# A change to a kernel

A Trainium2 kernel in raw Bass. Each change is traced through the code before it is run; then its result is given, and at the end why.

## The inputs

From the reference program:

~~~python
kernel_name = 'mk_gnn_preln_d4_gnn_r32_34ef06'
~~~

The reference program's inputs, by name, type and shape:

~~~text
x: float32 [3125, 256]
src: int32 [53125]
dst: int32 [53125]
edge_attr_4: float32 [53125, 4]
edge_attr_64: float32 [53125, 64]
L0_gnn_gamma: float32 [256]
L0_gnn_beta: float32 [256]
L0_gnn_W1: float32 [256, 256]
L0_gnn_a_src1: float32 [4, 64]
L0_gnn_a_dst1: float32 [4, 64]
L0_gnn_b1: float32 [256]
L0_gnn_W2: float32 [256, 256]
L0_gnn_a_src2: float32 [8, 32]
L0_gnn_a_dst2: float32 [8, 32]
L0_gnn_b2: float32 [256]
L0_gnn_Wu: float32 [512, 256]
L0_gnn_bu: float32 [256]
L1_gnn_mlp_w: float32 [5, 512, 256]
L1_gnn_mlp_b: float32 [5, 256]
L1_gnn_ew1: float32 [5, 1, 128]
L1_gnn_ew2: float32 [5, 3, 128]
L1_gnn_bn_g: float32 [5, 256]
L1_gnn_bn_b: float32 [5, 256]
L2_gnn_W: float32 [256, 256]
L2_gnn_b: float32 [256]
L3_gnn_W1: float32 [256, 576]
L3_gnn_b1: float32 [256]
L3_gnn_W2: float32 [256, 256]
L3_gnn_b2: float32 [256]
L3_gnn_W_ih: float32 [768, 256]
L3_gnn_b_ih: float32 [768]
L3_gnn_W_hh: float32 [768, 256]
L3_gnn_b_hh: float32 [768]
~~~

## The kernel

This version passes the check below. Parts that the changes do not touch are left out, as marked.

~~~python
from contextlib import ExitStack
import numpy as np
import concourse.bass as bass
from concourse import mybir
F32 = mybir.dt.float32
F16 = mybir.dt.float16
BF16 = mybir.dt.bfloat16
I32 = mybir.dt.int32
U32 = mybir.dt.uint32
ALU = mybir.AluOpType
ACT = mybir.ActivationFunctionType
AX = mybir.AxisListType
ET = mybir.EngineType
P = 128
N = 3125
NT = -(-N // P)
NP = NT * P
D = 256
E = 53125
CH = -(-E // P)
EP = CH * P
U = 4
GR = 128
NB = 4
S = GR * NB
GROUPS = S // U
CHX = CH + U
SL = 440
assert SL >= CH + NT - 1 and S >= CH + NT - 1 + NT * (U - 1) - (U - 1) and GROUPS % 4 == 0
# ... lines 30 to 36 stand in the diff
CT = GROUPS * CS
ROUNDS = GROUPS // 4
AT = 256
HALVES = 512
CARRY, AT_BITS = 512, 3
WIDE = 4 * CS * WD
# ... lines 43 to 49 stand in the diff
HW = 16
HD = 512
HEAD = HD // HW + 1
SUMS = HW * HEAD
ROW = SUMS + 4
HALF = ROW // 2
PLAN_CHUNKS = 34
ED = 64
PADSRC, PADDST = NP - 1, 4095
# ... lines 59 to 70 left out
PIECES = (0, 1) + tuple(range(PT, NT + 1, PT))
LAG = 3
LO = 2048.0
FEAT, FEAT_LO = NP - 64, NP - 32
# ... lines 75 to 79 left out
class Order:
    def __init__(self, engine, semaphore):
        self.engine, self.semaphore, self.base, self.n = engine, semaphore, 0, 0
    def did(self, instruction):
        instruction.then_inc(self.semaphore, 1)
        self.n += 1
        return self.n
    def need(self, n):
        self.engine.wait_ge(self.semaphore, self.base + n)
    def link(self, instruction):
        self.need(self.did(instruction))
    def skip(self, n):
        self.engine.nop().then_inc(self.semaphore, n)
        self.n += n
        return self.n
    def begin(self, per, first=0):
        self.start, self.per = self.base + self.n - first * per, per
    def enter(self, i):
        self.base, self.n = self.start + i * self.per, 0
    def leave(self, rounds):
        assert self.n == self.per, (self.n, self.per)
        self.base, self.n = self.start + rounds * self.per, 0
# ... lines 102 to 107 left out
def read_registers(nc, table, at, count, engine, top):
    _, values = nc.values_load_multi_w_load_instructions(
        table[0:1, bass.ds(at, count)], engines=[engine], min_val=0, max_val=top,
        skip_runtime_bounds_check_because="the table is clamped to this range when it is made")
    return values
def program(nc, a, out):
    top = ExitStack()
    with top:
# ... lines 116 to 127 left out
        def is_first(j):
            return isinstance(j, int) and j == 0
# ... lines 130 to 143 left out
        group_table = sb("group_table", [1, GROUPS], I32)
# ... lines 145 to 151 left out
        dinv_dram, dinv_out = dram("dinv_dram", [NP], F32), sem("dinv_out", True)
# ... lines 153 to 159 left out
        waits_passed = sem("waits_passed", True)
# ... lines 161 to 183 left out
        attr4_step = sb("attr4_step", [P, S, 4], F32, early)
# ... lines 185 to 190 left out
        count_dram = dram("count_dram", [NP, PITCH], F16)
# ... lines 192 to 196 left out
        with ExitStack() as ctx:
# ... lines 198 to 200 left out
            with nc.Block() as block:
                @block.sync
                def _(sp):
                    for rows, name, there in ((dst_raw, "dst", dst_in), (src_raw, "src", raw_in)):
                        sp.dma_start(rows[:], a[name][0:EP].rearrange("(b p e) -> p b e", b=KB, p=KP)).then_inc(there, 16)
                    sp.dma_start(next_raw[:].unsqueeze(2), a["dst"][P:P + EP].rearrange("(b p e) -> p b e", b=KB, p=KP)[:, :, 0:1]).then_inc(heads_in, 16)
# ... lines 207 to 226 left out
        def norm_vector(dve, name, source):
            order, var_ready, root_ready, scales_ready = (sem(name + x) for x in ("_order", "_var_ready", "_root_ready", "_scales_ready"))
# ... lines 229 to 269 left out
        def apply_tiles(source, target, ready):
            for t in range(NT):
                nc.scalar.activation(target[:, t, :], source[:, t, :], ACT.Relu, bias=shift[:, t:t + 1], scale=rstd[:, t:t + 1]).then_inc(ready, 1)
        with_acc = top.enter_context(ExitStack())
        acc = sb("acc", [P, NT, ROW], F32, with_acc)
# ... lines 275 to 281 left out
        with ExitStack() as ctx:
# ... lines 283 to 321 left out
            heads = acc[:, 16, 0:CH]
# ... lines 323 to 364 left out
            with nc.Block() as block:
                @block.gpsimd
                def _(pool):
# ... lines 368 to 370 left out
                    nc.gpsimd.iota(step_no_i, pattern=[[1, CT]], base=0, channel_multiplier=0).then_inc(iotas_made, 1)
                    nc.gpsimd.iota(iota_key_i[:], pattern=[[1, NT], [NT, WD]], base=0, channel_multiplier=0).then_inc(iotas_made, 1)
# ... lines 373 to 377 left out
                    for b in range(NB):
                        for rows, name in ((srcrow[:, b, :], "src"), (dstrow[:, b, :], "dst"),
                                           (attrrow[:, b].rearrange("p e c -> p (e c)"), "attr4")):
                            table = a[name].rearrange("(c e) -> c e", c=CHX) if name != "attr4" else \
# ... lines 382 to 470 left out
                def _(dve):
# ... lines 472 to 569 left out
                    flat = [KP, KB, P]
# ... lines 571 to 621 left out
                    flat = [GR, NB, P]
# ... lines 623 to 643 left out
                def _(act):
# ... lines 645 to 656 left out
                    for n in range(6):
                        at = slice(n % 2 * (CT // 2), (n % 2 + 1) * (CT // 2))
                        act.wait_ge(turned_ready, n + 1)
                        nc.scalar.copy((key_step, lo_step, window)[n // 2][:, at], turned[n % 4][0:(P, P, 1)[n // 2], 0:CT // 2]).then_inc(key_taken, 1)
        with ExitStack() as ctx:
# ... lines 662 to 768 left out
            with nc.Block() as block:
                @block.scalar
                def _(act):
                    for t in range(NT):
                        if t >= 2:
                            act.wait_ge(zT_ps, t - 1)
                        nc.scalar.activation(zs[:, t % 2, :], h0[:, t, :], ACT.Identity, bias=shift[:, t:t + 1],
                                             scale=rstd[:, t:t + 1]).then_inc(z_ready, 1)
# ... lines 777 to 797 left out
                def _(dve):
# ... lines 799 to 802 left out
                    for t in range(NT):
# ... lines 804 to 806 left out
                        own = acc[:, t, 0:SUMS].rearrange("p (h c) -> p h c", h=HW)
# ... lines 808 to 814 left out
                def _(sp):
                    sp.dma_start(dinv_dram.rearrange("(t p) -> p t", p=P), dinv[:]).then_inc(dinv_out, 16)
                    for t in range(NT):
                        sp.wait_ge(score_out, t + 1)
                        sp.dma_start(att_dram[t * P:(t + 1) * P, :], acc[:, t, :]).then_inc(rows_out, 16)
# ... lines 820 to 822 left out
        def rounds(engine, work):
            for k in range(4):
                work(k, k, 0)
            with engine.Fori(1, GROUPS // 4 - 1) as i:
                for k in range(4):
                    work(i * 4 + k, k, i)
            for k in range(4):
                work(GROUPS - 4 + k, k, GROUPS // 4 - 1)
        def within(j, ahead):
            return not isinstance(j, int) or j + ahead < GROUPS
        with ExitStack() as ctx:
# ... lines 834 to 836 left out
            with ExitStack() as inner:
                idx = [sb(f"idx{r}", [P, U], I32, inner) for r in range(4)]
                rows = [sb(f"rows{r}", [P, U, ROW], F32, inner) for r in range(4)]
# ... lines 840 to 851 left out
                taken = x_sb[:].bitcast(F16)
# ... lines 853 to 855 left out
                best = sb("best", [P, HW], F32, inner)
                fall = [sb(f"fall{q}", [P, HW], F32, inner) for q in range(2)]
                scale = [sb(f"scale{q}", [P, HW], F32, inner) for q in range(2)]
                p_out = ps("p_out", [P, 2, 512], F32, inner)
                counts = ps("counts", [P, CS * AT], F32, inner)
# ... lines 861 to 864 left out
                p_node = ps("p_node", [P, 512], F32, inner)
                p_top = p_node[:, 0:U * (HW + 1)].rearrange("p (u h) -> p u h", u=U)
                p_tab = p_node[:, P:P + 2 * U * HW].rearrange("p (u h) -> p u h", u=U)
# ... lines 868 to 878 stand in the diff
                    return rows[r][:, :, 0:SUMS].rearrange("p u (h c) -> p u h c", h=HW)[:, :, :, HEAD - 1]
                with nc.Block() as block:
                    @block.sync
                    def _(sp):
                        def work(g, k, i):
                            q = k % 2
                            if not (isinstance(g, int) and g < 2):
                                sp.wait_ge(run_ready, g - 1)
                                sp.wait_ge(hotT_ready, g - 1)
                                sp.nop().then_inc(waits_passed, 1)
                            for u in range(U):
                                sp.dma_start(pen[q][u * HW:(u + 1) * HW, :],
                                             pen_dram[bass.ds(g * (U * P) + u * P, P)].partition_broadcast(HW)).then_inc(rep_in[q], 16)
# ... lines 892 to 916 stand in the diff
                        def indices(g, r):
                            nc.scalar.copy(idx[r][:], src_step[:, bass.ds(g * U, U)]).then_inc(idx_ready, 1)
                        def take_scores(g, r, i):
                            act.wait_ge(rows_in[r], i * 64 + 64)
                            if not (isinstance(g, int) and g == 0):
                                act.wait_ge(turned_in, g)
# ... lines 923 to 929 stand in the diff
                                m = nc.scalar.activation(away[:, u, :], iota_row[:], ACT.Abs, bias=column(dl_step, g * U + u), scale=-1.0)
                            m.then_inc(away_ready, 1)
                            act.wait_ge(away_ready, g + 1)
                            nc.scalar.activation(hot[r][:], away[:], ACT.Relu, bias=1.0, scale=-1.0).then_inc(hot_ready, 1)
                        def node_hot(g, q, n):
                            act.wait_ge(rep_in[q], n * 80 + 80)
                            if not is_first(g):
                                act.wait_ge(tab_ready, g)
                            nc.scalar.activation(apart[:], dl_rep[q][:], ACT.Abs, bias=pidx[:, 0:1], scale=-1.0).then_inc(apart_ready, 1)
                            act.wait_ge(apart_ready, g + 1)
# ... lines 940 to 945 stand in the diff
                        def evacuate(b, n, r):
                            act.wait_ge(counted, n)
# ... lines 948 to 954 stand in the diff
                                           ).then_inc(evacuated, 1)
                        def work(j, k, i):
                            act.wait_ge(arg_ready, j + 1)
                            nc.scalar.activation(slots(k), zz[:], ACT.Exp).then_inc(weight_ready, 1)
                            if within(j, 2):
                                take_scores(j + 2, *after(k, i, 2))
                            if within(j, 1):
                                r, n = after(k, i, 1)
                                node_hot(j + 1, r % 2, n * 2 + r // 2)
                            if within(j, 2):
                                edge_hot(j + 2, (k + 2) % 4)
                            if within(j, 4):
                                indices(j + 4, k)
                            if within(j, 1):
                                rescale(j + 1, (k + 1) % 2)
                            evacuate(j, j + 1, i if k == 0 else None)
                            if isinstance(j, int) and j == 3:
                                act.wait_ge(blank_ready, 2)
                                act.dma_start(rec_dram[0:SL * P, :].rearrange("(p n r) c -> p n (r c)", p=P, r=BLANK),
                                              blank[:].rearrange("p r c -> p (r c)").unsqueeze(1).broadcast_to([P, SL // BLANK, BLANK * REC])
                                              ).then_inc(blank_out, 16)
# ... lines 976 to 983 left out
                        rounds(act, work)
                    @block.gpsimd
                    def _(pool):
                        def gather(r, u):
# ... lines 988 to 1001 stand in the diff
                            for u in range(U):
# ... lines 1003 to 1009 stand in the diff
                        def turn(g):
                            pe.wait_ge(scores_ready, g + 1)
                            if not is_first(g):
                                pe.wait_ge(rhs_ready, g)
                            pe.nop().then_inc(waits_passed, 1)
                            nc.tensor.transpose(p_in, scores[:], ident[:]).then_inc(turned_in, 1)
                        def turn_back(g):
                            pe.wait_ge(run_ready, g + 1)
                            if not is_first(g):
# ... lines 1019 to 1021 left out
                        def node_tops(g, r):
                            pe.wait_ge(rhs_ready, g + 1)
                            pe.wait_ge(hot_ready, g + 1)
                            if not is_first(g):
                                pe.wait_ge(arg_ready, g)
# ... lines 1027 to 1029 left out
                        def look_up(g, tile):
                            pe.wait_ge(hotT_ready, g + 1)
                            pe.wait_ge(hi_ready, g + 1)
                            if not is_first(g):
                                pe.wait_ge(arg_ready, g)
# ... lines 1035 to 1037 left out
                            m.then_inc(tab_ready, 1)
                        def add_up(j, k, u):
                            pe.wait_ge(msg_ready, j * U + u + 1)
                            if u == 0 and not is_first(j):
                                pe.wait_ge(added, j)
# ... lines 1043 to 1050 stand in the diff
                            if not is_first(j):
                                pe.wait_ge(evacuated, j)
                            for v in range(CS * AT // HALVES):
                                nc.tensor.matmul(counts[:, v * HALVES:(v + 1) * HALVES], ident16[:], nothing[:], start=True, stop=False,
                                                 skip_group_check=True)
                        def carry(at):
                            nc.tensor.matmul(counts[:, 0:WC].rearrange("p (k d) -> p k d", d=WD), ident16[:], taken[:, :, bass.ds(at, WD)],
# ... lines 1058 to 1061 left out
                        def work(j, k, tiles):
# ... lines 1063 to 1066 left out
                            (word,) = read_registers(nc, step_word, j, 1, ET.PE, 2 ** 24 - 1)
# ... lines 1068 to 1073 left out
                            pe.wait_ge(hots_ready, j + 1)
                            for v in range(CS):
                                m = count(q, v, at_word(word, v))
                            m.then_inc(counted, 1)
# ... lines 1078 to 1096 left out
                        def body(i, last):
                            tiles = read_registers(nc, group_table, i * 4 + 1, 3 if last else 4, ET.PE, NT - 1)
                            for k in range(4):
                                work(i * 4 + k, k, tiles)
                        pe.wait_ge(empty_ready, 1)
# ... lines 1102 to 1104 left out
                        look_up(0, read_registers(nc, group_table, 0, 1, ET.PE, NT - 1)[0])
                        turn(1)
                        body(0, False)
                        with pe.Fori(1, GROUPS // 4 - 1) as i:
                            body(i, False)
                        body(GROUPS // 4 - 1, True)
                    @block.vector
                    def _(dve):
# ... lines 1113 to 1115 left out
                        own_slots = acc[:, :, 0:SUMS].rearrange("p t (h c) -> p t h c", h=HW)[:, :, :, HEAD - 1]
                        o.link(TT(hi, own_slots, lo, ALU.add))
                        o.did(nc.vector.memset(own_slots, 1.0))
                        o.did(nc.vector.memset(acc[:, :, SUMS:], 0.0))
# ... lines 1120 to 1127 stand in the diff
                            nc.vector.tensor_tensor_scan(run[:], pen[q][:], p_in, -BIG, ALU.add, ALU.max).then_inc(run_ready, 1)
                        def run_ends(g):
                            grp = bass.ds(g * U, U)
                            dve.wait_ge(run_turned, g + 1)
                            TS(rhs[:, :, HW], last_step[:, grp], PRESENT, None, ALU.mult)
                            TT(rhs[:, :, 0:HW], p_run, last_step[:, grp].unsqueeze(2).broadcast_to([P, U, HW]), ALU.mult).then_inc(rhs_ready, 1)
# ... lines 1134 to 1136 left out
                        def node_max():
                            return TT(found[:], p_top[:, :, 0:HW], absent[:].unsqueeze(2).broadcast_to([P, U, HW]), ALU.add)
                        def group_max():
                            return nc.vector.tensor_reduce(best[:], found[:].rearrange("p u h -> p h u"), AX.X, ALU.max)
                        def with_own(tile):
                            return TT(best[:], best[:], flat(tab[:, bass.ds(tile, 1), 0:HW]), ALU.add)
# ... lines 1143 to 1146 left out
                        def falls(g, q, tile):
                            TT(fall[q][:], flat(tab[:, bass.ds(tile, 1), HW:]), best[:], ALU.subtract).then_inc(fall_ready, 1)
                        def new_top(g, tile):
                            dve.wait_ge(fall_ready, g + 1)
                            TT(flat(tab[:, bass.ds(tile, 1), HW:]), best[:], best[:], ALU.max).then_inc(hi_ready, 1)
                        def count_hots(g, q, first, last):
                            for v in range(first, last):
                                TS(lo_hot[q][:, v, :], iota_bf[:], column(lo_step, g * CS + v), None, ALU.is_equal)
                                one = TS(key_hot[q][:, v, :], iota_key[:], column(key_step, g * CS + v), None, ALU.is_equal)
                            if last == CS:
                                one.then_inc(hots_ready, 1)
                        def edge_places(k, i):
                            if k == 0:
                                return TS(own_tile[:], src_tile[:], column(iota_row, i), None, ALU.is_equal)
                            if k == 1:
                                return nc.vector.tensor_tensor_scan(run_place[:], own_tile[:], own_tile[:], column(offset, i), ALU.add, ALU.max)
                            if k == 2:
                                return TT(run_place[:], run_place[:], own_tile[:], ALU.mult)
                            return TT(place_sum[:], place_sum[:], run_place[:], ALU.add)
                        def weigh(j, k, u):
# ... lines 1167 to 1200 stand in the diff
                            weigh(j, k, 0)
                            if not ahead:
                                for u in range(1, U):
# ... lines 1204 to 1215 stand in the diff
                            o.need(n)
                            n = o.did(with_own(tile_after))
# ... lines 1218 to 1233 stand in the diff
                        tile = read_registers(nc, group_table, 0, 1, ET.DVE, NT - 1)[0]
                        run_up(0, 0, 0)
                        run_ends(0)
                        o.link(no_edge(0))
                        o.link(node_max())
                        o.link(group_max())
# ... lines 1240 to 1243 left out
                        new_top(0, tile)
                        count_hots(0, 0, 0, CS)
                        run_up(1, 1, 0)
# ... lines 1247 to 1264 stand in the diff
            with ExitStack() as inner:
                den = sb("den", [P, NT, HW], F32, inner)
                val = sb("val", [P, 5, HD], F32, inner)
# ... lines 1268 to 1285 left out
                with nc.Block() as block:
# ... lines 1287 to 1362 left out
                    def _(pe):
# ... lines 1364 to 1390 left out
                        for part, n in ((p_val[0], 4), (p_val[1], 2)):
                            first = 0 if n == 4 else 2 * D
# ... lines 1393 to 1399 left out
        with ExitStack() as ctx:
# ... lines 1401 to 1465 left out
            (turned, rest_ready, high_ready, low_ready, sums, low_out, agg_ready, news, new_ready, chunk_used, scales_ready,
             var_ready, root_ready, bn_order, scaled, w_loaded, new_taken, top_loaded) = (sem("l_" + x) for x in (
# ... lines 1468 to 1474 left out
            def load_chunk(sp, l, i, q):
                sp.wait_ge(chunk_used, l * NC + i * 2 + q + 1)
                sp.nop().then_inc(waits_passed, 1)
# ... lines 1478 to 1511 left out
            with nc.Block() as block:
# ... lines 1513 to 1549 left out
                def _(pe):
                    pe.nop().then_inc(chunk_used, 2)
                    with pe.Fori(0, LAYERS) as l:
                        pe.wait_ge(w_loaded, l * 16)
                        for t in range(NT + LAG):
                            if t < NT:
                                if t in PIECES:
                                    pe.wait_ge(scaled, l * (len(PIECES) - 1) + PIECES.index(t) + 1)
# ... lines 1558 to 1580 left out
                def _(act):
                    act.nop().then_inc(new_ready, 2)
                    def take_new(l, c):
                        act.wait_ge(news, l * (2 * NC) + c * 2 + 2)
                        for m in range(2):
                            act.wait_ge(new_taken, l * (2 * NC) + c * 2 + m + 3)
                            act.nop().then_inc(waits_passed, 1)
                            nc.scalar.activation(hT[:, m, bass.ds(c * W, W)], node_sum[m][:], ACT.Relu,
                                                 bias=bn_tab[:, bass.ds(l, 1), 0, m]).then_inc(new_ready, 1)
                    def norm_piece(piece):
                        own = slice(PIECES[piece] * P, min(PIECES[piece + 1] * P, FEAT))
                        for m in range(2):
                            r = nc.scalar.activation(hT[:, m, own], hT[:, m, own], ACT.Relu, bias=bn_rs[:, 2, m:m + 1],
                                                     scale=bn_rs[:, 1, m:m + 1])
# ... lines 1595 to 1683 left out
        with ExitStack() as ctx:
# ... lines 1685 to 1690 left out
            rows = [sb(f"g_rows{q}", [P, NP], F16, ctx) for q in range(2)]
# ... lines 1692 to 1771 left out
            with nc.Block() as block:
# ... lines 1773 to 1793 left out
                def _(pe):
                    def work(t, q, i):
                        pe.wait_ge(rowsT_in[q], i * 16 + 16)
                        pe.wait_ge(x_added, t + 1)
                        for k in range(NT):
                            m = nc.tensor.matmul(p_conv[q % 2][:].rearrange("p n d -> p (n d)"), rowsT[q][:, k, :],
                                                 hw_parts[:, k].rearrange("p n d -> p (n d)"), start=(k == 0), stop=(k == NT - 1))
                        m.then_inc(conv_ready, 1)
# ... lines 1802 to 1804 left out
                def _(act):
# ... lines 1806 to 1814 left out
                    def work(t, q, i):
                        count_row(t + 1, (q + 1) % 2, i * 2 + (q + 1) // 2)
                        low_sums(t, q, i)
# ... lines 1818 to 1821 left out
                def _(dve):
                    dve.nop().then_inc(x_added, 2)
                    o = Order(dve, g_order)
                    def finish(t, q):
# ... lines 1826 to 1832 left out
                        own = x_sb[:, bass.ds(t, 1), :].rearrange("p o d -> p (o d)")
                        nc.vector.scalar_tensor_tensor(own, sum_sb[q][:], inv_deg[q][:, 0:1], own, ALU.mult, ALU.add).then_inc(x_added, 1)
                    def work(t, q, i):
                        o.enter(t)
                        finish(t, q % 2)
# ... lines 1838 to 1842 left out
        with ExitStack() as ctx:
# ... lines 1844 to 1850 left out
            with ExitStack() as inner:
                row_parts = sb("row_parts", [P, NT, 3, D], BF16, inner)
                attr_w = sb("attr_w", [P, D], F32, inner)
                with ExitStack() as inmost:
# ... lines 1855 to 1860 left out
                    applied, turned, taken, products, row_ready, col_ready, col_out, w_zero, high_ready, rest_ready, mid_ready = (
                        sem("m_" + x) for x in ("applied", "turned", "taken", "products", "row_ready", "col_ready", "col_out", "w_zero",
                                                "high_ready", "rest_ready", "mid_ready"))
                    with nc.Block() as block:
# ... lines 1865 to 1915 left out
                        def _(dve):
# ... lines 1917 to 1921 left out
                            for t in range(NT + 2):
# ... lines 1923 to 1927 left out
                                if 1 <= t <= NT:
                                    dve.wait_ge(high_ready, t)
                                    own = row_f[:, (t - 1) % 4, :]
# ... lines 1931 to 1961 left out
                with nc.Block() as block:
# ... lines 1963 to 1981 left out
                    def _(pool):
                        def gather(g, q):
                            pool.wait_ge(idx_ready, g + 3)
                            pool.wait_ge(pre_added, g + 1)
                            pool.nop().then_inc(waits_passed, 1)
                            for u in range(4):
                                nc.gpsimd.indirect_dma_start(
                                    col_rows[q][:, u, :], None, col_dram,
                                    bass.IndirectOffsetOnAxis(ap=idx[q][:, u:u + 1].bitcast(U32), axis=0)).then_inc(rows_in[q], 16)
# ... lines 1991 to 1995 left out
                    def _(pe):
# ... lines 1997 to 2007 left out
                        def products(g, q, i, tiles):
                            pe.wait_ge(turned_sb, g + 1)
                            pe.wait_ge(pre_added, g + 1)
                            for v in range(2):
                                for half in range(2):
                                    own = slice(half * ED, (half + 1) * ED)
# ... lines 2014 to 2124 left out
                        def work(g, q, i, tiles, slot, n):
                            choose(g + 2, q, i + 1, slot, n)
                            sum_parts(g + 1, 1 - q, i + q)
                            add_sums(g, q, tiles)
# ... lines 2129 to 2158 left out
            stored = sem("stored")
# ... lines 2160 to 2177 left out
                    def store(t, q, i):
                        pool.wait_ge(rows_ready, t + 1)
                        pool.nop().then_inc(waits_passed, 1)
                        pool.dma_start(out[bass.ds(t * P, P), :], x_sb[:, bass.ds(t, 1), :].rearrange("p o d -> p (o d)")).then_inc(stored, 16)
# ... lines 2182 to 2195 left out
                    def work(t, q, i):
                        if not (isinstance(t, int) and t == NT - 1):
                            pe.wait_ge(copies, t + 1)
                            turn(t + 1, 1 - q)
                        pe.wait_ge(slot_ready, t + 1)
                        pe.wait_ge(rz_ready, t)
                        pe.wait_ge(tanh_in, t)
                        for k in range(2):
                            nc.tensor.matmul(p_rz[q][:], hslot[q][:, k, :], wh[:, k, 0:2 * D], start=(k == 0), stop=False)
                        for k in range(2):
                            nc.tensor.matmul(p_n[q][:, D:], hslot[q][:, k, :], wh[:, k, 2 * D:], start=(k == 0), stop=(k == 1))
                        pe.wait_ge(copies, t + 2)
                        for k in range(2):
                            nc.tensor.matmul(p_rz[q][:], aggT[q][:, k, :], wi[:, k, 0:2 * D], start=False, stop=(k == 1))
                        for k in range(2):
                            r = nc.tensor.matmul(p_n[q][:, 0:D], aggT[q][:, k, :], wi[:, k, 2 * D:], start=(k == 0), stop=(k == 1))
                        r.then_inc(gates_ps, 1)
# ... lines 2213 to 2222 left out
                    def work(t, q, i):
                        left = NT - t if isinstance(t, int) else NT
                        if left > 1:
                            take_sums(t + 1, 1 - q)
                        act.wait_ge(rz_ready, t + 2)
                        nc.scalar.activation(gates[q][:], gates[q][:], ACT.Sigmoid).then_inc(rz_done, 1)
                        if left > 2:
                            take_state(t + 2, q)
                        act.wait_ge(tanh_in, t + 2)
                        nc.scalar.activation(cand[q][:, 0:D], cand[q][:, 0:D], ACT.Tanh).then_inc(tanh_done, 1)
# ... lines 2233 to 2244 left out
                    def work(t, q, i):
                        o.enter(t)
                        left = NT - t if isinstance(t, int) else NT
                        if left > 2:
                            dve.wait_ge(turns, t + 1)
                            copy_sums(t + 2, q)
                        o.did(STT(gates[q][:], b2[:, 0:2 * D], column(degsrc, t), bh[:, 0:2 * D], ALU.mult, ALU.add))
                        o.did(STT(cand[q][:, 0:D], b2[:, 2 * D:], column(degsrc, t), bi[:, 2 * D:], ALU.mult, ALU.add))
                        dve.wait_ge(gates_ps, t + 2)
                        o.need(o.n)
                        TT(gates[q][:], p_rz[q][:], gates[q][:], ALU.add).then_inc(rz_ready, 1)
                        TT(cand[q][:, 0:D], p_n[q][:, 0:D], cand[q][:, 0:D], ALU.add)
                        o.link(TT(cand[q][:, D:], p_n[q][:, D:], bh[:, 2 * D:], ALU.add))
                        dve.wait_ge(rz_done, t + 1)
                        o.link(TT(cand[q][:, D:], cand[q][:, D:], gates[q][:, 0:D], ALU.mult))
                        TT(cand[q][:, 0:D], cand[q][:, 0:D], cand[q][:, D:], ALU.add).then_inc(tanh_in, 1)
                        dve.wait_ge(tanh_done, t + 1)
                        own = x_sb[:, bass.ds(t, 1), :].rearrange("p o d -> p (o d)")
                        o.did(TT(own, own, cand[q][:, 0:D], ALU.add))
                        o.link(TT(cand[q][:, D:], h3[:, bass.ds(t, 1), :].rearrange("p o d -> p (o d)"), cand[q][:, 0:D], ALU.subtract))
                        o.link(TT(cand[q][:, D:], cand[q][:, D:], gates[q][:, D:], ALU.mult))
                        TT(own, own, cand[q][:, D:], ALU.add).then_inc(rows_ready, 1)
# ... lines 2267 to 2286 left out
    def padded(array, rows, fill=0):
# ... lines 2288 to 2307 left out
~~~

## The check

Each version is built for the chip and then run in the instruction-level simulator with its race detector on. The run must end, and the outputs must be finite and agree with the reference within bounds. A version can fail by a data race, a semaphore race, a deadlock, NaN or inf, wrong values, a read of memory that it has not written, or a refusal by the build. The simulator fills memory that was never written with NaN and refuses most reads of bytes that still belong to an earlier tile.

## Change 1, to the kernel above

~~~diff
--- before.py
+++ after.py
@@ -30,7 +30,8 @@
 KB = 4
 KP = CH // KB
 PRESENT = 2.0 ** 100
-PER = 11
+PER = 10
+PIECE = (0, 7, 13, 19, 25)
 WD = 10
 WC = WD * NT
 CS = 6
@@ -43,7 +44,7 @@
 PITCH = 3584
 TENTH, TENTH_BITS = 3277, 15
 assert KP * KB == CH and WC <= AT and WIDE + WD <= AT and CT % 2 == 0 and CT // 2 <= 512
-assert CT >= CH + -(-NP // WD) and (CT - CH + 1) * WD <= PITCH and 4096 * TENTH < 2 ** 24
+assert CT >= CH + -(-NP // WD) and (CT - CH - 4 * CS + 1) * WD + AT <= PITCH and PIECE[-1] == NT and 4096 * TENTH < 2 ** 24
 HJ = 425
 HP = E // HJ
 HB = 17
@@ -868,11 +869,11 @@
                 rows_in = [sem(f"a_rows_in{r}") for r in range(4)]
                 rep_in = [sem(f"a_rep_in{q}") for q in range(2)]
                 (idx_ready, scores_ready, turned_in, run_ready, run_turned, rhs_ready, hot_ready, away_ready, tops, fall_ready, hi_ready,
-                 scale_ready, hotT_ready, tab_ready, arg_ready, weight_ready, msg_ready, sums_ready, added,
+                 scale_ready, hotT_ready, tab_ready, arg_ready, weight_ready, msg_ready, summed, scaled, added,
                  hots_ready, counted, evacuated, empty_ready, x_out, stored, apart_ready, g_order) = (sem("a_" + x) for x in (
                      "idx_ready", "scores_ready", "turned_in", "run_ready", "run_turned", "rhs_ready", "hot_ready", "away_ready", "tops",
                      "fall_ready", "hi_ready", "scale_ready", "hotT_ready", "tab_ready", "arg_ready", "weight_ready", "msg_ready",
-                     "sums_ready", "added", "hots_ready", "counted", "evacuated", "empty_ready", "x_out", "stored", "apart_ready", "order"))
+                     "summed", "scaled", "added", "hots_ready", "counted", "evacuated", "empty_ready", "x_out", "stored", "apart_ready", "order"))
                 def heads(ap):
                     return ap.rearrange("p (h c) -> p h c", h=HW)
                 def slots(r):
@@ -892,25 +893,33 @@
                             sp.dma_start(dl_rep[q][:], dl_dram[bass.ds(g * U, U), :].partition_broadcast(P)).then_inc(rep_in[q], 16)
                             if isinstance(g, int) and g == 1:
                                 sp.dma_start(x_dram, x_sb[:]).then_inc(x_out, 16)
-                            if k == 3 and not is_first(i):
-                                store(i - 1, i)
-                        def store(r, i):
-                            sp.wait_ge(evacuated, i * 4)
+                            if not (isinstance(i, int) and i < 2):
+                                store(i - 2, PIECE[k], PIECE[k + 1], i * 64 + (k * 16 - 112))
+                        def store(r, first, last, before):
+                            sp.wait_ge(evacuated, r * 4 + 4)
                             sp.nop().then_inc(waits_passed, 1)
-                            sp.wait_ge(stored, i * 16)
+                            sp.wait_ge(stored, before)
                             sp.nop().then_inc(waits_passed, 1)
                             table = store_table[:].rearrange("o r v -> o (r v)")
-                            (to,) = read_registers(nc, table, r * 2, 1, ET.SP, PITCH - WIDE)
+                            (to,) = read_registers(nc, table, r * 2, 1, ET.SP, PITCH - AT)
                             (side,) = read_registers(nc, table, r * 2 + 1, 1, ET.SP, AT)
-                            sp.dma_start(count_dram.rearrange("(k p) n -> p k n", p=P)[:, :, bass.ds(to, WIDE)],
-                                         taken[:, :, bass.ds(side, WIDE)]).then_inc(stored, 16)
+                            sp.dma_start(count_dram.rearrange("(k p) n -> p k n", p=P)[:, first:last, bass.ds(to, AT)],
+                                         taken[:, first:last, bass.ds(side, AT)]).then_inc(stored, 16)
                         sp.nop().then_inc(stored, 16)
-                        rounds(sp, work)
+                        for i in range(2):
+                            for k in range(4):
+                                work(i * 4 + k, k, i)
+                        with sp.Fori(2, ROUNDS - 1) as i:
+                            for k in range(4):
+                                work(i * 4 + k, k, i)
+                        for k in range(4):
+                            work(GROUPS - 4 + k, k, ROUNDS - 1)
                         sp.dma_start(wu[:], a["Wu"].rearrange("(k p) d -> p k d", k=4)).then_inc(c_in, 16)
                         for name, w in (("b1", slice(0, 256)), ("b2", slice(256, HD)), ("bu", slice(HD, HD + D))):
                             sp.dma_start(brow[:, w], a[name].partition_broadcast(P)).then_inc(c_in, 16)
-                        store(ROUNDS - 1, ROUNDS)
-                        sp.wait_ge(stored, ROUNDS * 16 + 16)
+                        for r in range(ROUNDS - 2, ROUNDS):
+                            store(r, 0, NT, (ROUNDS - 2) * 64 + (r - ROUNDS + 2) * 16 + 16)
+                        sp.wait_ge(stored, (ROUNDS - 2) * 64 + 48)
                         sp.dma_start(x_sb[:], x_dram).then_inc(x_back, 16)
                     @block.scalar
                     def _(act):
@@ -923,7 +932,7 @@
                             nc.scalar.copy(scores[:].rearrange("p (u h) -> p u h", u=U), slots(r)).then_inc(scores_ready, 1)
                         def edge_hot(g, r):
                             if not (isinstance(g, int) and g < 4):
-                                act.wait_ge(sums_ready, g - 3)
+                                act.wait_ge(summed, (g - 3) * U)
                             if not (isinstance(g, int) and g == 0):
                                 act.wait_ge(hot_ready, g)
                             for u in range(U):
@@ -940,6 +949,8 @@
                             nc.scalar.activation(hotT[:], apart[:], ACT.Relu, bias=1.0, scale=-1.0).then_inc(hotT_ready, 1)
                         def rescale(g, q):
                             act.wait_ge(fall_ready, g + 1)
+                            if not (isinstance(g, int) and g < 2):
+                                act.wait_ge(scaled, g - 1)
                             nc.scalar.activation(scale[q][:], fall[q][:], ACT.Exp).then_inc(scale_ready, 1)
                         def after(k, i, n):
                             return (k + n) % 4, i + (k + n) // 4
@@ -948,7 +959,7 @@
                             if is_first(b):
                                 act.wait_ge(empty_ready, 2)
                             if r is not None and not is_first(r):
-                                act.wait_ge(stored, r * 16)
+                                act.wait_ge(stored, r * 64 - 48)
                             (at,) = read_registers(nc, take_table[:].rearrange("o r k -> o (r k)"), b, 1, ET.Activation, HALVES - CS * WD)
                             nc.scalar.copy(taken[:, :, bass.ds(at, CS * WD)].rearrange("p k (v d) -> p v k d", v=CS),
                                            counts[:].rearrange("p (v c) -> p v c", v=CS)[:, :, 0:WC].rearrange("p v (k d) -> p v k d", d=WD)
@@ -988,14 +999,27 @@
                             nc.gpsimd.indirect_dma_start(
                                 rows[r][:, u, :], None, att_dram,
                                 bass.IndirectOffsetOnAxis(ap=idx[r][:, u:u + 1].bitcast(U32), axis=0)).then_inc(rows_in[r], 16)
-                        def work(j, k, i):
+                        def work(j, k, tiles):
                             if within(j, 3):
                                 pool.wait_ge(idx_ready, j + 4)
-                                if not is_first(j):
-                                    pool.wait_ge(sums_ready, j)
+                                for u in range(U):
+                                    if not is_first(j):
+                                        pool.wait_ge(summed, j * U - (U - 1 - u))
+                                    pool.nop().then_inc(waits_passed, 1)
+                                    gather((k + 3) % 4, u)
+                            scale_sums(j, k % 2, tiles[k])
+                        def scale_sums(j, q, tile):
+                            pool.wait_ge(scale_ready, j + 1)
+                            pool.nop().then_inc(waits_passed, 1)
+                            if not is_first(j):
+                                pool.wait_ge(added, j)
                                 pool.nop().then_inc(waits_passed, 1)
-                                for u in range(U):
-                                    gather((k + 3) % 4, u)
+                            own = heads(acc[:, bass.ds(tile, 1), 0:SUMS].rearrange("p o s -> p (o s)"))
+                            nc.gpsimd.tensor_tensor(own, own, scale[q][:].unsqueeze(2).broadcast_to([P, HW, HEAD]), ALU.mult).then_inc(scaled, 1)
+                        def body(i):
+                            tiles = read_registers(nc, group_table, i * 4, 4, ET.Pool, NT - 1)
+                            for k in range(4):
+                                work(i * 4 + k, k, tiles)
                         nc.gpsimd.memset(nothing[:], 0.0).then_inc(empty_ready, 1)
                         for g in range(3):
                             pool.wait_ge(idx_ready, g + 1)
@@ -1003,7 +1027,10 @@
                                 gather(g, u)
                         pool.wait_ge(x_out, 16)
                         nc.gpsimd.memset(x_sb[:], 0.0).then_inc(empty_ready, 1)
-                        rounds(pool, work)
+                        body(0)
+                        with pool.Fori(1, ROUNDS - 1) as i:
+                            body(i)
+                        body(ROUNDS - 1)
                         pool.wait_ge(blank_out, 16)
                     @block.tensor
                     def _(pe):
@@ -1043,8 +1070,7 @@
                             for side in range(2):
                                 m = nc.tensor.matmul(p_out[:, side, 0:HALF], hot[k][:, u, :], rows[k][:, u, side * HALF:(side + 1) * HALF],
                                                      start=(u == 0), stop=(u == U - 1))
-                            if u == U - 1:
-                                m.then_inc(sums_ready, 1)
+                            m.then_inc(summed, 1)
                         def clear(j):
                             if isinstance(j, int) and j == 1:
                                 pe.wait_ge(empty_ready, 2)
@@ -1120,8 +1146,6 @@
                         o.link(STT(hi, hi, 0.2, hi, ALU.mult, ALU.max))
                         def flat(ap):
                             return ap.rearrange("p o s -> p (o s)")
-                        def over(ap, n):
-                            return ap.unsqueeze(2).broadcast_to([P, HW, n])
                         def run_up(g, q, i):
                             dve.wait_ge(rep_in[q], i * 80 + 80)
                             dve.wait_ge(turned_in, g + 1)
@@ -1167,34 +1191,33 @@
                             row = heads(rows[k][:, u, 0:SUMS])
                             TT(row[:, :, 0:HEAD - 1], row[:, :, 0:HEAD - 1], row[:, :, HEAD - 1:].broadcast_to([P, HW, HEAD - 1]),
                                ALU.mult).then_inc(msg_ready, 1)
-                        def scale_sums(j, q, tile):
-                            dve.wait_ge(scale_ready, j + 1)
-                            if not is_first(j):
-                                dve.wait_ge(added, j)
-                            own = heads(flat(acc[:, bass.ds(tile, 1), 0:SUMS]))
-                            return o.did(TT(own, own, over(scale[q][:], HEAD), ALU.mult))
                         def add_sums(j, tile):
-                            dve.wait_ge(sums_ready, j + 1)
+                            dve.wait_ge(scaled, j + 1)
+                            dve.wait_ge(summed, j * U + U)
                             own = flat(acc[:, bass.ds(tile, 1), :]).rearrange("p (s n) -> p s n", s=2)
                             TT(own, own, p_out[:, :, 0:HALF], ALU.add).then_inc(added, 1)
-                        def work(j, k, i, tile_before, tile_after):
+                        def work(j, k, i, tile_before, tile_after, places):
                             o.enter(j)
                             q = k % 2
                             before, ahead = not is_first(j), within(j, 1)
                             dve.wait_ge(rows_in[k], i * 64 + 64)
                             dve.wait_ge(tab_ready, j + 1)
                             n = o.did(TT(zz[:], p_tab[:, :, 0:HW], slots(k), ALU.add))
+                            TT(rows[k][:, :, SUMS:], attr4_step[:, bass.ds(j * U, U), :], rows[k][:, :, SUMS:], ALU.mult)
                             o.need(n)
                             n = o.did(STT(zz[:], zz[:], 0.2, zz[:], ALU.mult, ALU.max))
+                            if ahead:
+                                if before:
+                                    dve.wait_ge(counted, j)
+                                count_hots(j + 1, 1 - q, 0, 1)
                             o.need(n)
                             n = o.did(TT(zz[:], zz[:], p_tab[:, :, HW:], ALU.subtract))
-                            TT(rows[k][:, :, SUMS:], attr4_step[:, bass.ds(j * U, U), :], rows[k][:, :, SUMS:], ALU.mult)
+                            if ahead:
+                                count_hots(j + 1, 1 - q, 1, 2)
                             o.need(n)
                             TS(zz[:], zz[:], 0.0, None, ALU.min).then_inc(arg_ready, 1)
-                            n = scale_sums(j - 1, 1 - q, tile_before) if before else o.skip(1)
                             if ahead:
                                 run_ends(j + 1)
-                            o.need(n)
                             if before:
                                 add_sums(j - 1, tile_before)
                             dve.wait_ge(weight_ready, j + 1)
@@ -1204,12 +1227,10 @@
                                     weigh(j, k, u)
                                 return
                             n = o.did(no_edge(j + 1))
-                            if before:
-                                dve.wait_ge(counted, j)
-                            count_hots(j + 1, 1 - q, 0, 1)
+                            count_hots(j + 1, 1 - q, 2, 3)
                             o.need(n)
                             n = o.did(node_max())
-                            count_hots(j + 1, 1 - q, 1, 2)
+                            count_hots(j + 1, 1 - q, 3, 4)
                             o.need(n)
                             n = o.did(group_max())
                             weigh(j, k, 1)
@@ -1218,16 +1239,18 @@
                             weigh(j, k, 2)
                             o.need(n)
                             n = o.did(bent())
-                            o.did(edge_places(k, i))
+                            if places:
+                                o.did(edge_places(k, i))
+                            else:
+                                o.skip(1)
                             o.need(n)
                             n = o.did(top_of(tile_after))
-                            count_hots(j + 1, 1 - q, 2, 3)
+                            count_hots(j + 1, 1 - q, 4, 5)
                             o.need(n)
                             falls(j + 1, 1 - q, tile_after)
-                            count_hots(j + 1, 1 - q, 3, 4)
                             new_top(j + 1, tile_after)
                             weigh(j, k, 3)
-                            count_hots(j + 1, 1 - q, 4, CS)
+                            count_hots(j + 1, 1 - q, 5, CS)
                             if within(j, 2):
                                 run_up(j + 2, q, (i + (k + 2) // 4) * 2 + (k + 2) % 4 // 2)
                             assert o.n == PER
@@ -1247,18 +1270,17 @@
                         o.begin(PER)
                         tiles = (None, *read_registers(nc, group_table, 0, 5, ET.DVE, NT - 1))
                         for k in range(4):
-                            work(k, k, 0, tiles[k], tiles[k + 2])
-                        with dve.Fori(1, GROUPS // 4 - 1) as i:
-                            tiles = read_registers(nc, group_table, i * 4 - 1, 6, ET.DVE, NT - 1)
-                            for k in range(4):
-                                work(i * 4 + k, k, i, tiles[k], tiles[k + 2])
+                            work(k, k, 0, tiles[k], tiles[k + 2], True)
+                        for first, last, places in ((1, NT, True), (NT, ROUNDS - 1, False)):
+                            with dve.Fori(first, last) as i:
+                                tiles = read_registers(nc, group_table, i * 4 - 1, 6, ET.DVE, NT - 1)
+                                for k in range(4):
+                                    work(i * 4 + k, k, i, tiles[k], tiles[k + 2], places)
                         tiles = (*read_registers(nc, group_table, GROUPS - 5, 5, ET.DVE, NT - 1), None)
                         for k in range(4):
-                            work(GROUPS - 4 + k, k, GROUPS // 4 - 1, tiles[k], tiles[k + 2])
+                            work(GROUPS - 4 + k, k, GROUPS // 4 - 1, tiles[k], tiles[k + 2], False)
                         o.need(o.n)
                         tile = tiles[4]
-                        n = scale_sums(GROUPS - 1, 1, tile)
-                        o.need(n)
                         add_sums(GROUPS - 1, tile)
                         dve.wait_ge(added, GROUPS)
                         nc.vector.tensor_copy(F_sb[:], acc[:, :, SUMS:].rearrange("p t c -> p c t"))
~~~

### Trace

1. Hunks in order.
- Constants: `PER` goes from 11 to 10, `PIECE` is new, and the `PITCH` assert changes.
- Semaphores: `sums_ready` becomes `summed`, and `scaled` is new.
- SP: `store` is split into four k-ranges of width `AT`, two rounds late, with its own loops.
- ACT: `edge_hot` waits on `summed`, `rescale` on `scaled`, and `evacuate` on a new `stored` value.
- Pool: gathers are released per `u`, and it now multiplies `acc` by `scale`.
- PE: every `add_up` increments `summed`.
- DVE: `scale_sums` is gone, `add_sums` has two waits, the `attr4_step` product and `count_hots` move, and `edge_places` depends on `places`. The loop is split at `NT`.

2. Constants. NT=25, NP=3200, CH=416, CS=6, GROUPS=128, CT=768, ROUNDS=32, WIDE=240, AT=256. The assert gives (768-416-24+1)*10+256 = 3546 <= 3584, and `PIECE[-1]` = 25. Both hold.

3. Store chain. The nop puts `stored` at 16.
- Round 2 stores r=0. `before` = 2*64+16k-112 = 16, 32, 48, 64, and the chain ends at 80.
- Round 3, k=0 wants 80.
- Round 31, k=3 wants 1920 and leaves 1936.
- The tail wants 30*64+16 = 1936, then 1952. The final wait is 1920+48 = 1968.

All agree, and only one piece is in flight at a time, so partial DMA increments cannot meet a wait early.

4. Can `evacuate` overwrite `taken` under a store? Round i waits for 64i-48. Once r=i-2 is stored the value is 16+64(i-1) = 64i-48. Equal. The `to` and `side` table makers are left out. With sides 0 and 256, the 256-wide read stays clear of the other side. Columns 240 to 255 of a store hold zeros or old finite counts. The next round starts no further than 240 on and covers them. For the last round they lie past the last window. `nc.gpsimd.memset(x_sb[:], 0.0)` precedes the first evacuation through `empty_ready` 2.

5. Does the late store deadlock ACT? `evacuate(4i)` needs SP to pass g=4i+3, which needs `run_ready` 4i+2 and `hotT_ready` 4i+2. `run_up(4i+1)` is issued in DVE work 4i-1. `node_hot(4i+1)` comes before `evacuate(4i)` in ACT's work 4i. There is no cycle.

6. Gathers. Pool work j refills `rows[(k+3)%4]`, last used by group j-1. Slot u is free at `summed` >= 4(j-1)+u+1 = 4j-3+u, which is exactly `j * U - (U - 1 - u)`. At j=1 the values are 1, 2, 3, 4. PE's matmul for u follows `msg_ready` for u, so the DVE access is covered too. `edge_hot(g)` needs group g-4 complete, which is (g-3)*4. It matches.

7. Multiplication on Pool. The operands `acc` and `scale` are SBUF F32, legal for GpSimd. Each core keeps its own partitions. It waits for `scale_ready` j+1 and `added` j, and DVE waits for `scaled` j+1 before adding. `rescale(g)` waits for `scaled` g-1, which is the reader of group g-2.
 The DVE wait on `scale_ready` was removed. It also protected `fall[q]` before it was rewritten. `dve.wait_ge(scaled, j + 1)` now reaches it through Pool's own wait, so the order holds. At the last group, `scaled` reaches 128 from `body(ROUNDS - 1)`, whose tiles are entries 124 to 127.

8. Cycle check. DVE work j needs `scaled` j, from Pool work j-1. That needs `added` j-1 (DVE work j-1), `scale_ready` j (ACT work j-2) and `summed` 4(j-1). None of these needs DVE work j. The earlier `counted` j wait follows `tab_ready` j+1. The printed PE count stands ahead of the left-out lines of its work, where the look-up presumably lies. No cycle shows in print.

9. Count hots. The ranges are 0-1, 1-2, 2-3, 3-4, 4-5 and 5-6, complete, and `counted` is waited before the first of them. The moved `attr4_step` product still precedes `msg_ready` on the same in-order engine.

10. `edge_places` is cut for rounds 25 to 31. Source ids stay at or below 3199, so tile 25 or later never matches and the contribution would be zero. Values are unaffected.

11. Order counts in one DVE work: the three `zz` steps make 3, then `no_edge` 4, `node_max` 5, `group_max` 6, `with_own` 7, `bent` 8, places or skip 9, and `top_of` 10. PER=10 holds.

12. Is the skip a faithful stand-in for entry 9? The lines are `n = o.did(bent())`, `o.skip(1)`, `o.need(n)`, `n = o.did(top_of(tile_after))`. For j=100 (i=25) the base is B. `with_own` was awaited at B+7. `bent` is issued with its completion increment to B+8. `skip` runs `self.engine.nop().then_inc(self.semaphore, n)`. The Trainium skill's PSUM page says a nop is a sequencer instruction: its increment can fire once earlier work is dispatched, before it completes. So the nop can raise the count from B+7 to B+8 while `bent` is running.

13. Then `o.need(n)`, which waits for B+8, is satisfied by the nop instead of by `bent`. `top_of` can read what `bent` is still writing. In rounds 0 to 24 entry 9 was a real DVE instruction, completing after `bent`, so B+8 meant `bent`. The old skip at j=0 was different: its `need(n)` counted the skip itself, and all earlier entries had been awaited, so no smaller count was ambiguous. Here two increments can meet one wait, in each of the 27 groups from 100 to 126. Group 127 returns earlier.

14. Nothing between `bent` and the wait closes it, since no other wait or drain stands there. What stays open is whether the race check treats a nop on this queue as ordered behind the datapath. By the skill's wording it is not.

15. Weighing. The store chain, Pool scaling, gather release and counts all close on arithmetic. The one fault is the early nop increment on `g_order` ahead of the `bent` wait. It would be met first as a wait that different increments can meet, with a data race on the `bent` result behind it. The forecast is a semaphore race. A pass remains possible if nop increments are kept in completion order.

Verdict before the run: it fails with a semaphore race (chance of passing: 37 in 100).

### Result

The version failed with a data race.

~~~text
RaceCondition: Single-core race (core 0)
READ(best) without proper synchronization with prior op WRITE(best) which is DVE instruction #3848, but this READ is only synchronized with DVE instructions through #3846.
Prior Instruction I-5666 : DVE TensorScalarPtr wait:S[a_order]>=R[DVE_tmp_5663] out=[dt.float32@best_set:[[16, 128], [1, 16]]] in=[dt.float32@best_set:[[16, 128], [1, 16]], 0.2, dt.float32@best_set:[[16, 128], [1, 16]]] op0=AluOpType.mult reverse0=False op1=AluOpType.max reverse1=False apply_transpose=False is_tensor_scalar_addr=False is_scalar_tensor_tensor=True is_tensor_tensor_scan=False negate_second_output=False  update:S[a_order]++1
Current Instruction I-5671 : DVE TensorTensor out=[dt.float32@best_set:[[16, 128], [1, 16]]] in=[dt.float32@best_set:[[16, 128], [1, 16]], dt.float32@tab_set:R[DVE_tmp_5676][[800, 128], [1, 16]]] op=AluOpType.max  update:S[a_order]++1
~~~

## Trying a fix

Steps 12 and 13 found this: prior I-5666, DVE #3848, is `bent`; current I-5671 is `top_of` reading `best`; #3846 is `with_own`. A repair must wait for `bent` before `skip` increments `a_order`, keeping ten counts, so the nop moves behind the wait. No other printed use repeats the slip.

~~~diff
--- before.py
+++ after.py
@@ -1242,7 +1242,7 @@
                             if places:
                                 o.did(edge_places(k, i))
-                            else:
+                            o.need(n)
+                            if not places:
                                 o.skip(1)
-                            o.need(n)
                             n = o.did(top_of(tile_after))
                             count_hots(j + 1, 1 - q, 4, 5)
~~~

Only `bent` can now supply B+8; the nop adds B+9 after that wait, and `top_of` supplies B+10, so `PER` = 10 still holds and the wait before `falls` still needs both. With `places` true the order is unchanged. The race stopped the run near group 100, so the last rounds, the final two stores and the output values remain untested; their printed arithmetic closes. Chance of passing: 87 in 100.

The patched version passed the check.

The run confirms that awaiting `bent` before the nop removes the fault, and that values and later rounds pass; the patched version was not run on a chip. The patch cures it, gives up no printed overlap and adds no wait. "A repair must wait for `bent` before `skip` increments" is too strong: `o.need(o.n)` after the skip, counting both increments, would also order `top_of`. No other printed place needs mending.

## Why change 1 failed

The deciding rule comes from the PSUM page: a nop's increment waits only for dispatch of earlier work, not for completion. Before change 1 the entry after `bent`, then the tenth of eleven, was `edge_places` in each of these groups, a DVE instruction whose increment came after that of `bent`.

A chip could be harmed too (not run). The VectorE page reports stale same-engine reads without a semaphore, including in the last columns just written, and no DVE engine instruction stands between the two.

The trace in hindsight. Steps 12 to 14 reached the cause and the right pair. The false step is 15, which ranked "a wait that different increments can meet" first and put the race on `best` behind it. It assumed, unchecked, that two increments from one engine on `a_order` would be reported as a semaphore race. The old `o.skip(1)` at group 0 does not settle that, since every earlier entry had been awaited there. Steps 12 and 13 had themselves shown the unprotected read of `best`, and that pointed to the data race.

Step 8 leans on "presumably" for the PE order, which is not a closing line; the patched version's pass shows no deadlock there. Recounted, the 27 groups (24 in the loop, 3 after it), the store values 16 to 1968 and the ten entries are right.

To carry over. When a counted instruction is replaced by a nop increment, check whether an earlier, not yet awaited instruction shares the count: its wait can pass on the nop, leaving the data it guarded unordered, which the checker reported here as a data race.
